# A change to a kernel

A Trainium2 kernel in Tile. Each change is traced through the code before it is run; then its result is given, and at the end why.

## The inputs

From the reference program:

~~~python
kernel_name = 'mk_conv_attn_hybrid_d2_conv_nhwc96_b0d37e'
~~~

The reference program's inputs, by name, type and shape:

~~~text
x: float32 [4, 64, 64, 96]
L0_conv_ln_gamma: float32 [96]
L0_conv_ln_beta: float32 [96]
L0_conv_W_in: float32 [96, 4896]
L0_conv_b_in: float32 [4896]
L0_conv_W_out: float32 [96, 96]
L0_conv_b_out: float32 [96]
L1_attn_Wqkv: float32 [96, 288]
L1_attn_bqkv: float32 [288]
L1_attn_Wff: float32 [96, 96]
L1_attn_bff: float32 [96]
L1_ffn_W1: float32 [384, 96]
L1_ffn_b1: float32 [384]
L1_ffn_W2: float32 [96, 384]
L1_ffn_b2: float32 [96]
~~~

## The kernel

This version passes the check below. Lines that stand in the diff are not repeated here, as marked.

~~~python
from contextlib import ExitStack
import concourse.bass as bass
import concourse.tile as tile
from concourse import mybir
from concourse.masks import make_identity
from concourse._compat import with_exitstack
F32 = mybir.dt.float32
F32R = mybir.dt.float32r
F16 = mybir.dt.float16
F8 = mybir.dt.float8e5
AF = mybir.ActivationFunctionType
ALU = mybir.AluOpType
AX = mybir.AxisListType
P = 128
B, H, W, C = 4, 64, 64, 96
L = H * W
S = 16
CA = C + 1
# ... lines 19 to 26 stand in the diff
D = C // HEADS
# ... lines 28 to 33 stand in the diff
    tc: tile.TileContext,
    x: bass.AP,
    ln_gamma: bass.AP,
    ln_beta: bass.AP,
    w_in: bass.AP,
    b_in: bass.AP,
    w_out: bass.AP,
    b_out: bass.AP,
    wqkv: bass.AP,
    bqkv: bass.AP,
    wff: bass.AP,
    bff: bass.AP,
    w1: bass.AP,
    b1: bass.AP,
    w2: bass.AP,
    b2: bass.AP,
    out: bass.AP,
):
    nc = tc.nc
    PSUM = bass.MemoryType.PSUM
# ... lines 54 to 72 stand in the diff
        load_x(0, i)
    ident = const.tile([P, P], F32, name="ident")
    make_identity(nc, ident)
    ones = const.tile([P, P], F32, name="ones")
    nc.gpsimd.memset(ones, 1.0)
    mhalf = const.tile([P, G], F32, name="mhalf")
    nc.gpsimd.memset(mhalf, -0.5)
    fold = const.tile([P, 32], F32, name="fold")
# ... lines 81 to 90 stand in the diff
        out=hmask, in_=hmask, compare_op=ALU.is_ge, fill=0.0, base=0,
        pattern=[[-D, HEADS], [0, D]], channel_multiplier=1,
    )
    nc.gpsimd.affine_select(
        out=hmask, in_=hmask, compare_op=ALU.is_ge, fill=0.0, base=D - 1,
        pattern=[[D, HEADS], [0, D]], channel_multiplier=-1,
    )
    gam = const.tile([C, 1], F32, name="gam")
    nc.scalar.dma_start(gam, ln_gamma.unsqueeze(1))
    bet = const.tile([C, 1], F32, name="bet")
    nc.scalar.dma_start(bet, ln_beta.unsqueeze(1))
    prologue = ExitStack()
    stage = prologue.enter_context(tc.tile_pool(name="stage", bufs=1))
    def split_weights(dst, src, lo_engine):
        nc.scalar.copy(dst[0:C, 0], src)
        lo_engine.tensor_tensor(dst[0:C, 1], src, dst[0:C, 0].bitcast(F32), ALU.subtract)
        v = dst.bitcast(F32)
        nc.sync.dma_start(v[C:P, 0], v[64:C, 0])
# ... lines 109 to 114 stand in the diff
        nc.scalar.dma_start(b_dug[:, k : k + 1], b_in[k * C : (k + 1) * C].unsqueeze(1))
# ... lines 116 to 123 stand in the diff
        row = stage.tile([1, C * S], F32, tag="row", name=f"row_{c0}")
        nc.scalar.dma_start(row, b_in[c0 : c0 + C * S].unsqueeze(0))
        rowp = stage.tile([1, NCG, S, 32], F32, tag="rowp", name=f"rowp_{c0}")
        nc.gpsimd.tensor_copy(rowp, row.rearrange("k (g c s) -> k g s c", g=NCG, s=S))
        per_cg = []
        for cg in range(NCG):
            t = const.tile([P, 3, NSH * P], F32R, tag=f"w{k}{cg}", name=f"w{k}{cg}")
            src = raw[:, cg * 32 * S : (cg + 1) * 32 * S].rearrange("k (c s) -> k s c", s=S)
            split_weights(
                t.rearrange("k n (s c) -> k n s c", s=S), src, nc.vector if cg % 2 else nc.gpsimd
            )
# ... lines 135 to 146 stand in the diff
    nc.scalar.dma_start(w_o[C:CA, :], b_out.unsqueeze(0))
    w_qkv = const.tile([CA, 3 * C], F32, name="w_qkv")
    nc.scalar.dma_start(w_qkv[0:C, :], wqkv)
    nc.scalar.dma_start(w_qkv[C:CA, :], bqkv.unsqueeze(0))
    w_ff = const.tile([C, C], F32, name="w_ff")
    nc.scalar.dma_start(w_ff, wff)
# ... lines 153 to 159 stand in the diff
    nc.scalar.dma_start(kvff[C:CA, :], bff.unsqueeze(0))
    w1_q = const.tile([C, HID], F8, name="w1_q")
    w2_q = const.tile([P, NK, C], F8, name="w2_q")
    b1_q = const.tile([P, NK], F32, name="b1_q")
    b2_q = const.tile([P, C], F32, name="b2_q")
    w1_sb = stage.tile([P, NK, C], F32, name="w1_sb")
# ... lines 166 to 173 stand in the diff
    nc.vector.tensor_copy(w1_q, w1_ps, saturate=False)
# ... lines 175 to 181 stand in the diff
    nc.vector.tensor_copy(b1_q, b1_8)
    b2_sb = stage.tile([P, C], F32, name="b2_sb")
    nc.scalar.dma_start(b2_sb, b2.partition_broadcast(P))
    b2_8 = stage.tile([P, C], F8, name="b2_8")
    nc.vector.tensor_copy(b2_8, b2_sb, saturate=False)
# ... lines 187 to 471 stand in the diff
    "L1_ffn_b1", "L1_ffn_W2", "L1_ffn_b2",
]
_OUTS = [((B, H, W, C), "float32")]
def kernel(**inputs):
    import numpy as _np
    import concourse.bacc as _bacc
    import concourse.tile as _tile
    from concourse import mybir as _mybir
    from concourse.bass_utils import run_bass_kernel_spmd as _run
    nc = _bacc.Bacc("TRN2", target_bir_lowering=False, num_devices=1)
    arrays, args = {}, []
    for name in _INS:
        a = _np.ascontiguousarray(inputs[name])
        arrays[f"in_{name}_dram"] = a
        args.append(nc.dram_tensor(f"in_{name}_dram", a.shape, _mybir.dt.from_np(a.dtype), kind="ExternalInput").ap())
    for i, (shape, dtype) in enumerate(_OUTS):
        dt = _mybir.dt.from_np(_np.dtype(dtype))
        args.append(nc.dram_tensor(f"out_{i}_dram", shape, dt, kind="ExternalOutput").ap())
    with _tile.TileContext(nc) as tc:
        conv_attn_hybrid_kernel(tc, *args)
    r = _run(nc, [arrays], core_ids=[0])
    got = tuple(r.results[0][f"out_{i}_dram"] for i in range(len(_OUTS)))
    return got[0]
~~~

## The check

Each version is built for the chip and then run in the instruction-level simulator with its race detector on. The run must end, and the outputs must be finite and agree with the reference within bounds. A version can fail by a data race, a semaphore race, a deadlock, NaN or inf, wrong values, a read of memory that it has not written, or a refusal by the build. The simulator fills memory that was never written with NaN and refuses most reads of bytes that still belong to an earlier tile. Tile gives a tile its slot at its first write; tiles of one tag take their slots in the order in which the code first writes them, while other ready work may be reordered; a deadlock over slots is found when the kernel is built.

## Change 1, to the kernel above

~~~diff
--- before.py
+++ after.py
@@ -19,8 +19,10 @@
 J = 4
 TC = P * J
 NCH = L // TC
+N = B * NCH
 NCG = C // 32
 NSH = S // 4
+NT = NCG * NSH
 G = 32
 GR = C // G
 HEADS = 6
@@ -28,6 +30,10 @@
 HID = 4 * C
 NK = HID // P
 A0, B0, C0 = 3 * C, 3 * C + C * S, 3 * C + 2 * C * S
+FRONT = -22
+GN0, GN_EVERY = 22, 6
+FFN0 = 15
+DRAIN_EVERY = 2
 @with_exitstack
 def conv_attn_hybrid_kernel(
     ctx: ExitStack,
@@ -54,19 +60,19 @@
     const = ctx.enter_context(tc.tile_pool(name="const", bufs=1))
     big = ctx.enter_context(tc.tile_pool(name="big", bufs=2))
     small = ctx.enter_context(tc.tile_pool(name="small", bufs=4))
-    pab = ctx.enter_context(tc.tile_pool(name="pab", bufs=3, space=PSUM))
-    pc = ctx.enter_context(tc.tile_pool(name="pc", bufs=2, space=PSUM))
-    pm = ctx.enter_context(tc.tile_pool(name="pm", bufs=2, space=PSUM))
-    pg = ctx.enter_context(tc.tile_pool(name="pg", bufs=1, space=PSUM))
+    psum = ctx.enter_context(tc.tile_pool(name="psum", bufs=1, space=PSUM))
+    BANKS = {"A": 2, "B": 1, "C": 1, "Y": 1, "M": 2, "G": 1}
+    def bank(tag, shape, name):
+        return psum.tile(shape, F32, tag=tag, name=name, bufs=BANKS[tag])
     x_v = x.rearrange("b h w c -> b (h w c)").rearrange(
-        "b (i p j c) -> b i p j c", i=NCH, p=P, j=J
+        "b (i j p c) -> b i p j c", i=NCH, p=P, j=J
     )
     out_v = out.rearrange("b h w c -> b (h w c)").rearrange(
-        "b (i p j c) -> b i p j c", i=NCH, p=P, j=J
+        "b (i j p c) -> b i p j c", i=NCH, p=P, j=J
     )
     xt = {}
     def load_x(b, i):
-        t = big.tile([P, J, C], F32, tag="x", name=f"x_{b}_{i}", bufs=2 * NCH + 2)
+        t = big.tile([P, J, C], F32, tag="x", name=f"x_{b}_{i}", bufs=2 * NCH + 5)
         nc.sync.dma_start(t, x_v[b, i])
         xt[b, i] = t
     for i in range(NCH):
@@ -81,10 +87,6 @@
     nc.gpsimd.tensor_tensor(fold, ident[:, 0:32], ident[:, 32:64], ALU.add)
     nc.gpsimd.tensor_tensor(fold, fold, ident[:, 64:96], ALU.add)
     nc.gpsimd.tensor_tensor(fold, fold, ident[:, 96:128], ALU.add)
-    sel = const.tile([P, NCG, C], F32, name="sel")
-    nc.gpsimd.memset(sel, 0.0)
-    for cg in range(NCG):
-        nc.gpsimd.tensor_copy(sel[:, cg, cg * 32 : (cg + 1) * 32], fold)
     hmask = const.tile([C, HEADS, D], F32, name="hmask")
     nc.gpsimd.memset(hmask, D ** -0.5)
     nc.gpsimd.affine_select(
@@ -109,6 +111,22 @@
         nc.sync.dma_start(v[C:P, 1], v[64:C, 1])
         nc.sync.dma_start(v[0:64, 2], v[0:64, 0])
         nc.sync.dma_start(v[64:P, 2], v[0:64, 1])
+    def split_rows(xs, xl, lo):
+        nc.sync.dma_start(xl[0:64, :].bitcast(F32), lo[0:64, :].bitcast(F32))
+        nc.sync.dma_start(xl[64:P, :].bitcast(F32), lo[0:64, :].bitcast(F32))
+        nc.sync.dma_start(xs[C:P, :].bitcast(F32), lo[64:C, :].bitcast(F32))
+    def project(ps, wt, split):
+        xs, xl = split
+        for n, mv in enumerate((xs, xs, xl)):
+            nc.tensor.matmul(ps, lhsT=wt[:, n], rhs=mv, start=(n == 0), stop=(n == 2))
+    bets = stage.tile([P, 2], F32R, name="bets")
+    betl = stage.tile([P, 2], F32R, name="betl")
+    betlo = stage.tile([C, 2], F32R, name="betlo")
+    nc.scalar.copy(bets[0:C, :], bet.to_broadcast([C, 2]))
+    nc.vector.tensor_tensor(
+        betlo, bet.to_broadcast([C, 2]), bets[0:C, :].bitcast(F32), ALU.subtract
+    )
+    split_rows(bets, betl, betlo)
     w_dug = const.tile([P, 3, 3 * C], F32R, name="w_dug")
     b_dug = const.tile([C, 3], F32, name="b_dug")
     for k in range(3):
@@ -116,8 +134,13 @@
     raw = stage.tile([C, A0], F32, name="raw0")
     nc.scalar.dma_start(raw, w_in[:, 0:A0])
     split_weights(w_dug, raw, nc.vector)
+    bias_ps = bank("M", [P, 3, NCG, NSH, 2], "bias_ps")
+    dug_ps = bank("Y", [C, 3, 2], "dug_ps")
+    for k in range(3):
+        project(dug_ps[:, k], w_dug[:, :, k * C : (k + 1) * C], (bets, betl))
+    nc.vector.tensor_tensor(b_dug, b_dug, dug_ps[:, :, 0], ALU.add)
     w_bac, b_bac = [], const.tile([P, 3, NCG, NSH], F32, name="b_bac")
-    bias_ps = pm.tile([P, 3, NCG, NSH], F32, tag="pm", name="bias_ps")
+    brow_ps = bank("C", [P, 3, NCG, NSH], "brow_ps")
     for k, c0 in enumerate((B0, A0, C0)):
         raw = stage.tile([C, C * S], F32, name=f"raw_{c0}")
         nc.scalar.dma_start(raw, w_in[:, c0 : c0 + C * S])
@@ -135,12 +158,14 @@
             per_cg.append(t)
             for sh in range(NSH):
                 nc.tensor.matmul(
-                    bias_ps[:, k, cg, sh : sh + 1],
+                    brow_ps[:, k, cg, sh : sh + 1],
                     lhsT=rowp[:, cg, sh * 4 : (sh + 1) * 4, :].rearrange("k s c -> k (s c)"),
                     rhs=ones[0:1, 0:1], start=True, stop=True,
                 )
+                project(bias_ps[:, k, cg, sh], t[:, :, sh * P : (sh + 1) * P], (bets, betl))
         w_bac.append(per_cg)
-    nc.vector.tensor_copy(b_bac, bias_ps)
+    nc.vector.tensor_copy(b_bac, brow_ps)
+    nc.vector.tensor_tensor(b_bac, b_bac, bias_ps[:, :, :, :, 0], ALU.add)
     w_b, w_a, w_c = w_bac
     w_o = const.tile([CA, C], F32, name="w_o")
     nc.scalar.dma_start(w_o[0:C, :], w_out)
@@ -153,7 +178,7 @@
     w_qt = const.tile([CA, CA], F32, name="w_qt")
     nc.gpsimd.memset(w_qt[C:CA, :], 0.0)
     nc.gpsimd.memset(w_qt[C:CA, C:CA], 1.0)
-    t_ps = pm.tile([C, CA], F32, tag="pm", name="wq_ps")
+    t_ps = bank("A", [C, CA], "wq_ps")
     nc.tensor.transpose(t_ps, w_qkv[:, 0:C], ident[:CA, :CA])
     nc.vector.tensor_copy(w_qt[0:C, :], t_ps)
     kvff = const.tile([CA, C], F32, name="kvff")
@@ -166,8 +191,8 @@
     nc.scalar.dma_start(w1_sb, w1.rearrange("(m p) k -> p m k", p=P))
     w2_sb = stage.tile([C, HID], F32, name="w2_sb")
     nc.scalar.dma_start(w2_sb, w2)
-    w1_ps = pm.tile([C, HID], F32, tag="pm", name="w1_ps")
-    w2_ps = pm.tile([P, NK, C], F32, tag="pm", name="w2_ps")
+    w1_ps = bank("A", [C, HID], "w1_ps")
+    w2_ps = bank("B", [P, NK, C], "w2_ps")
     for m in range(NK):
         nc.tensor.transpose(w1_ps[:, m * P : (m + 1) * P], w1_sb[:, m, :], ident)
         nc.tensor.transpose(w2_ps[:, m, :], w2_sb[:, m * P : (m + 1) * P], ident[:C, :C])
@@ -175,7 +200,7 @@
     nc.vector.tensor_copy(w2_q, w2_ps, saturate=False)
     b1_sb = stage.tile([NK, P], F32, name="b1_sb")
     nc.scalar.dma_start(b1_sb, b1.rearrange("(m p) -> m p", p=P))
-    b1_ps = pm.tile([P, NK], F32, tag="pm", name="b1_ps")
+    b1_ps = bank("A", [P, NK], "b1_ps")
     nc.tensor.transpose(b1_ps, b1_sb, ident[:NK, :NK])
     b1_8 = stage.tile([P, NK], F8, name="b1_8")
     nc.vector.tensor_copy(b1_8, b1_ps, saturate=False)
@@ -187,285 +212,471 @@
     nc.vector.tensor_copy(b2_q, b2_8)
     prologue.close()
     work = ctx.enter_context(tc.tile_pool(name="work", bufs=2))
-    yg_t, xa_t = [], []
+    yg = const.tile([CA, TC], F32, name="yg")
+    nc.gpsimd.memset(yg[C:CA, :], 1.0)
+    xa_t = []
     for r in range(2):
-        t = const.tile([CA, TC], F32, tag=f"yg{r}", name=f"yg{r}")
-        nc.gpsimd.memset(t[C:CA, :], 1.0)
-        yg_t.append(t)
         t = const.tile([P, J, CA], F32, tag=f"xa{r}", name=f"xa{r}")
         nc.gpsimd.memset(t[:, :, C:CA], 1.0)
         xa_t.append(t)
+    acc = bank("G", [P, 512], "acc")
+    gram_ps = acc[0:CA, 0:CA]
+    gs_ps = acc[0:1, 128:512]
+    gq_ps = acc[32:33, 128:512]
+    nc.vector.memset(acc, 0.0)
     def rsqrt(dst, var, eps):
         nc.gpsimd.tensor_scalar(dst, var, eps, None, ALU.add)
         nc.gpsimd.tensor_tensor(dst, dst, mhalf[:, : dst.shape[1]], ALU.pow)
-    def layer_norm(dst, src, eps, nm):
-        st = small.tile([P, J, 6], F32, tag="st", name=f"st_{nm}")
-        mv = small.tile([P, J, 2], F32, tag="mv", name=f"mv_{nm}")
-        for j in range(J):
-            nc.vector.bn_stats(st[:, j, :], src[:, j, :])
-        for j in range(J):
-            nc.vector.bn_aggr(mv[:, j, :], st[:, j, :])
-        rstd = small.tile([P, J], F32, tag="rstd", name=f"rstd_{nm}")
-        rsqrt(rstd, mv[:, :, 1], eps)
-        for j in range(J):
-            nc.vector.tensor_scalar(
-                dst[:, j, 0:C], src[:, j, :], mv[:, j, 0:1], rstd[:, j : j + 1],
-                ALU.subtract, ALU.mult,
-            )
+    class LayerNorm:
+        def __init__(self, eps, nm):
+            self.eps, self.nm = eps, nm
+        def stats(self, src):
+            st = small.tile([P, J, 6], F32, tag="st", name=f"st_{self.nm}")
+            self.mv = small.tile([P, J, 2], F32, tag="mv", name=f"mv_{self.nm}")
+            for j in range(J):
+                nc.vector.bn_stats(st[:, j, :], src[:, j, :])
+            for j in range(J):
+                nc.vector.bn_aggr(self.mv[:, j, :], st[:, j, :])
+        def rstd(self):
+            self.r = small.tile([P, J], F32, tag="rstd", name=f"rstd_{self.nm}")
+            rsqrt(self.r, self.mv[:, :, 1], self.eps)
+        def apply(self, dst, src):
+            nmr = small.tile([P, J], F32, tag="nmr", name=f"nmr_{self.nm}")
+            nc.vector.scalar_tensor_tensor(
+                nmr, self.mv[:, :, 0], -1.0, self.r, ALU.mult, ALU.mult
+            )
+            for j in range(J):
+                nc.scalar.activation(
+                    dst[:, j, 0:C], src[:, j, :], AF.Identity,
+                    bias=nmr[:, j : j + 1], scale=self.r[:, j : j + 1],
+                )
+        def apply_vector(self, dst, src):
+            for j in range(J):
+                nc.vector.tensor_scalar(
+                    dst[:, j, 0:C], src[:, j, :], self.mv[:, j, 0:1], self.r[:, j : j + 1],
+                    ALU.subtract, ALU.mult,
+                )
     gnm, gnr = {}, {}
     inv_n = 1.0 / (L * GR)
+    def by_group(t):
+        return t.unsqueeze(1).unsqueeze(3).to_broadcast([P, J, G, GR])
+    def grouped(t):
+        return t.rearrange("p j (g r) -> p j g r", r=GR)
     def group_sum(ps, dst):
         nc.vector.tensor_reduce(
             dst, ps.rearrange("p (j g r) -> p g j r", j=J, g=G), AX.XY, ALU.add
         )
-    def gn_mean(b):
-        ps = pm.tile([P, J * C], F32, tag="pm", name=f"gns_{b}")
+    def flat(t):
+        return t.rearrange("p j c -> p (j c)")
+    def gn_first():
+        b = 0
+        ps = bank("M", [P, J * C], "gns")
         for i in range(NCH):
             nc.tensor.matmul(
-                ps, lhsT=ones, rhs=xt[b, i].rearrange("p j c -> p (j c)"),
-                start=(i == 0), stop=(i == NCH - 1),
-            )
-        m = small.tile([P, G], F32, tag="gnm", name=f"gnm_{b}", bufs=2)
+                ps, lhsT=ones, rhs=flat(xt[b, i]), start=(i == 0), stop=(i == NCH - 1)
+            )
+        m = small.tile([P, G], F32, tag="gnm", name="gnm_0", bufs=2)
         group_sum(ps, m)
         nc.vector.tensor_scalar_mul(m, m, inv_n)
         gnm[b] = m
-    def gn_var(b):
-        ps = pm.tile([P, J * C], F32, tag="pm", name=f"gnq_{b}")
+        ps = bank("M", [P, J * C], "gnq")
         for i in range(NCH):
-            t = big.tile([P, J, C], F32, tag="gn", name=f"gv_{b}_{i}")
-            nc.gpsimd.tensor_tensor(
-                t.rearrange("p j (g r) -> p j g r", r=GR),
-                xt[b, i].rearrange("p j (g r) -> p j g r", r=GR),
-                gnm[b].unsqueeze(1).unsqueeze(3).to_broadcast([P, J, G, GR]),
-                ALU.subtract,
-            )
+            t = work.tile([P, J, C], F32, tag="xc", name=f"xc_{b}_{i}", bufs=1)
+            nc.gpsimd.tensor_tensor(grouped(t), grouped(xt[b, i]), by_group(m), ALU.subtract)
             sq = work.tile([P, J * C], F32, tag="sq", name=f"sq_{b}_{i}", bufs=1)
-            nc.scalar.activation(sq, t.rearrange("p j c -> p (j c)"), AF.Square)
+            nc.scalar.activation(sq, flat(t), AF.Square)
             nc.tensor.matmul(ps, lhsT=ones, rhs=sq, start=(i == 0), stop=(i == NCH - 1))
-        v = small.tile([P, G], F32, tag="gnv", name=f"gnv_{b}", bufs=2)
+        v = small.tile([P, G], F32, tag="gnv", name="gnv_0", bufs=2)
         group_sum(ps, v)
         nc.vector.tensor_scalar_mul(v, v, inv_n)
-        r = small.tile([P, G], F32, tag="gnr", name=f"gnr_{b}", bufs=2)
+        r = small.tile([P, G], F32, tag="gnr", name="gnr_0", bufs=2)
         rsqrt(r, v, 1e-5)
         gnr[b] = r
-    def conv_front(b, i):
-        t = big.tile([P, J, C], F32, tag="gn", name=f"gn_{b}_{i}")
-        nc.gpsimd.tensor_tensor(
-            t.rearrange("p j (g r) -> p j g r", r=GR),
-            xt[b, i].rearrange("p j (g r) -> p j g r", r=GR),
-            gnm[b].unsqueeze(1).unsqueeze(3).to_broadcast([P, J, G, GR]),
-            ALU.subtract,
-        )
-        nc.gpsimd.tensor_tensor(
-            t.rearrange("p j (g r) -> p j g r", r=GR),
-            t.rearrange("p j (g r) -> p j g r", r=GR),
-            gnr[b].unsqueeze(1).unsqueeze(3).to_broadcast([P, J, G, GR]),
-            ALU.mult,
-        )
-        layer_norm(t, t, 1e-3, f"c_{b}_{i}")
-        ps = pm.tile([C, J, P], F32, tag="pm", name=f"xnt_ps_{b}_{i}")
-        for j in range(J):
-            nc.tensor.transpose(ps[:, j, :], t[:, j, :], ident)
-        xn = work.tile([C, TC], F32, tag="xn", name=f"xn_{b}_{i}", bufs=1)
-        nc.scalar.activation(
-            xn.rearrange("c (p j) -> c j p", j=J), ps, AF.Identity, bias=bet, scale=gam
-        )
-        xs = work.tile([P, TC], F32R, tag="xs", name=f"xs_{b}_{i}")
-        lo = work.tile([C, TC], F32R, tag="lo", name=f"lo_{b}_{i}", bufs=1)
-        xl = work.tile([P, TC], F32R, tag="xl", name=f"xl_{b}_{i}")
-        nc.scalar.copy(xs[0:C, :], xn)
-        nc.vector.tensor_tensor(lo, xn, xs[0:C, :].bitcast(F32), ALU.subtract)
-        nc.sync.dma_start(xl[0:64, :].bitcast(F32), lo[0:64, :].bitcast(F32))
-        nc.sync.dma_start(xl[64:P, :].bitcast(F32), lo[0:64, :].bitcast(F32))
-        nc.sync.dma_start(xs[C:P, :].bitcast(F32), lo[64:C, :].bitcast(F32))
-        split[b, i] = xs, xl
-    split, rep = {}, {}
-    gate, ysum, state = {}, {}, {}
-    def project(pool, tag, nm, b, i, wt, m):
-        xs, xl = split[b, i]
-        ps = pool.tile([m, TC], F32, tag=tag, name=f"{nm}_{b}_{i}")
-        for n, mv in enumerate((xs, xs, xl)):
-            nc.tensor.matmul(ps, lhsT=wt[:, n], rhs=mv, start=(n == 0), stop=(n == 2))
-        return ps
-    def conv_gate(b, i):
-        d_ps = project(pab, "pab", "dps", b, i, w_dug[:, :, 2 * C :], C)
-        d = work.tile([C, TC], F32, tag="d", name=f"d_{b}_{i}", bufs=1)
-        nc.scalar.activation(d, d_ps, AF.Identity, bias=b_dug[:, 2:3])
-        u_ps = project(pab, "pab", "ups", b, i, w_dug[:, :, 0:C], C)
-        du = work.tile([C, TC], F32, tag="du", name=f"du_{b}_{i}", bufs=1)
-        nc.vector.scalar_tensor_tensor(du, u_ps, b_dug[:, 0:1], d, ALU.add, ALU.mult)
-        ps = project(pab, "pab", "gps", b, i, w_dug[:, :, C : 2 * C], C)
-        g = work.tile([C, TC], F32, tag="gate", name=f"gate_{b}_{i}")
-        nc.scalar.activation(g, ps, AF.Sigmoid, bias=b_dug[:, 1:2])
-        gate[b, i] = g
-        for cg in range(NCG):
-            for nm, src in (("d4", d), ("du4", du)):
-                t = work.tile([P, TC], F32, tag=nm, name=f"{nm}_{b}_{i}_{cg}", bufs=4)
-                for s in range(4):
-                    nc.sync.dma_start(t[s * 32 : (s + 1) * 32, :], src[cg * 32 : (cg + 1) * 32, :])
-                rep[nm, b, i, cg] = t
-    def conv_main(b, i, cg):
-        nm = f"{b}_{i}_{cg}"
-        d4, du4 = rep.pop(("d4", b, i, cg)), rep.pop(("du4", b, i, cg))
-        def proj(pool, wt, sh, n, tag):
-            return project(pool, tag, f"{n}{sh}_{cg}", b, i, wt[cg][:, :, sh * P : (sh + 1) * P], P)
-        bu = []
-        for sh in range(NSH):
-            b_ps = proj(pab, w_b, sh, "bps", "pab")
-            t = work.tile([P, TC], F32, tag="bu", name=f"bu{sh}_{nm}", bufs=4)
-            nc.scalar.activation(t, b_ps, AF.Identity, bias=b_bac[:, 0, cg, sh : sh + 1])
-            nc.gpsimd.tensor_tensor(t, t, du4, ALU.mult)
-            bu.append(t)
-        st = state.get((b, cg))
-        st_new = small.tile([P, NSH], F32, tag=f"state{cg}", name=f"state_{nm}", bufs=2)
-        ys = work.tile([P, TC], F32, tag="ys", name=f"ys_{nm}", bufs=4)
-        ch = []
-        for sh in range(NSH):
-            a_ps = proj(pab, w_a, sh, "aps", "pab")
-            da = work.tile([P, TC], F32, tag="da", name=f"da{sh}_{nm}")
+    steps = {}
+    def at(step, fn, *args):
+        steps.setdefault(step, []).append((fn, args))
+    def group_norm(b, s0):
+        v = {}
+        def first():
+            v["c_ps"] = bank("M", [P, J * C], f"gnc_ps_{b}")
+            nc.tensor.matmul(v["c_ps"], lhsT=ones, rhs=flat(xt[b, 0]), start=True, stop=True)
+        def centre():
+            v["c"] = small.tile([P, G], F32, tag="gnc", name=f"gnc_{b}", bufs=2)
+            group_sum(v["c_ps"], v["c"])
+            nc.vector.tensor_scalar_mul(v["c"], v["c"], 1.0 / (TC * GR))
+            nc.vector.memset(acc[0:33, 128:512], 0.0)
+        def sub(n):
+            t = work.tile([P, J, C], F32, tag="xc", name=f"xc_{b}_{n}", bufs=1)
+            nc.gpsimd.tensor_tensor(grouped(t), grouped(xt[b, n]), by_group(v["c"]), ALU.subtract)
+            v["t"] = t
+        def square(n):
+            sq = work.tile([P, J * C], F32, tag="sq", name=f"sq_{b}_{n}", bufs=1)
+            nc.scalar.activation(sq, flat(v["t"]), AF.Square)
+            v["sq"] = sq
+        def sums(n):
+            last = n == NCH - 1
+            nc.tensor.matmul(
+                gs_ps, lhsT=ones[:, 0:1], rhs=flat(v["t"]), start=False, stop=last,
+                skip_group_check=True,
+            )
+            nc.tensor.matmul(
+                gq_ps, lhsT=ones[:, 0:1], rhs=v["sq"], start=False, stop=last,
+                skip_group_check=True,
+            )
+        def reduce():
+            t = small.tile([1, 2 * G], F32, tag="gsq", name=f"gsq_{b}", bufs=2)
+            group_sum(gs_ps, t[:, 0:G])
+            group_sum(gq_ps, t[:, G : 2 * G])
+            v["s"] = t
+        def spread():
+            v["m_ps"] = bank("M", [P, 2, G], f"gnm_ps_{b}")
+            nc.tensor.matmul(
+                v["m_ps"].rearrange("p k g -> p (k g)"), lhsT=ones[0:1, :], rhs=v["s"],
+                start=True, stop=True,
+            )
+        def moments():
+            m = small.tile([P, G], F32, tag="gnm", name=f"gnm_{b}", bufs=2)
+            w = small.tile([P, G], F32, tag="gnv", name=f"gnv_{b}", bufs=2)
+            dm = small.tile([P, G], F32, tag="gnd", name=f"gnd_{b}", bufs=2)
+            nc.vector.tensor_scalar_mul(dm, v["m_ps"][:, 0, :], inv_n)
+            nc.vector.tensor_tensor(m, dm, v["c"], ALU.add)
+            nc.vector.tensor_tensor(dm, dm, dm, ALU.mult)
             nc.vector.scalar_tensor_tensor(
-                da, a_ps, b_bac[:, 1, cg, sh : sh + 1], d4, ALU.add, ALU.mult
-            )
-            h = work.tile([P, TC], F32, tag="h", name=f"h{sh}_{nm}", bufs=3)
+                w, v["m_ps"][:, 1, :], inv_n, dm, ALU.mult, ALU.subtract
+            )
+            gnm[b], v["w"] = m, w
+        def root():
+            gnr[b] = small.tile([P, G], F32, tag="gnr", name=f"gnr_{b}", bufs=2)
+            rsqrt(gnr[b], v["w"], 1e-5)
+        at(s0 + GN0 - 6, first)
+        at(s0 + GN0 - 5, centre)
+        for n in range(NCH):
+            at(s0 + GN0 + GN_EVERY * n - 8, load_x, b, n)
+            at(s0 + GN0 + GN_EVERY * n, sub, n)
+            at(s0 + GN0 + GN_EVERY * n + 1, square, n)
+            at(s0 + GN0 + GN_EVERY * n + 2, sums, n)
+        e = s0 + GN0 + GN_EVERY * (NCH - 1) + 3
+        at(e, reduce)
+        at(e + 1, spread)
+        at(e + 2, moments)
+        at(e + 3, root)
+    split, rep, gate = {}, {}, {}
+    def front(b, i, s0):
+        nm = f"{b}_{i}"
+        v, ln = {}, LayerNorm(1e-3, f"c_{nm}")
+        def centre():
+            v["t"] = big.tile([P, J, C], F32, tag="z", name=f"z_{nm}")
+            nc.gpsimd.tensor_tensor(
+                grouped(v["t"]), grouped(xt[b, i]), by_group(gnm[b]), ALU.subtract
+            )
+        def scale():
+            nc.gpsimd.tensor_tensor(
+                grouped(v["t"]), grouped(v["t"]), by_group(gnr[b]), ALU.mult
+            )
+        def transpose():
+            v["ps"] = bank("M", [C, TC], f"xnt_ps_{nm}")
+            for j in range(J):
+                nc.tensor.transpose(v["ps"][:, j * P : (j + 1) * P], v["t"][:, j, :], ident)
+        def high():
+            v["xs"] = work.tile([P, TC], F32R, tag="xs", name=f"xs_{nm}")
+            nc.scalar.activation(v["xs"][0:C, :], v["ps"], AF.Copy, scale=gam)
+        def low():
+            lo = work.tile([C, TC], F32R, tag="lo", name=f"lo_{nm}", bufs=1)
+            v["xl"] = work.tile([P, TC], F32R, tag="xl", name=f"xl_{nm}")
+            nc.vector.scalar_tensor_tensor(
+                lo, v["ps"], gam, v["xs"][0:C, :].bitcast(F32), ALU.mult, ALU.subtract
+            )
+            split_rows(v["xs"], v["xl"], lo)
+            split[b, i] = v["xs"], v["xl"]
+        def copies(tag, src):
+            for cg in range(NCG):
+                t = work.tile([P, TC], F32, tag=tag, name=f"{tag}_{nm}_{cg}", bufs=5)
+                for q in range(4):
+                    nc.sync.dma_start(t[q * 32 : (q + 1) * 32, :], src[cg * 32 : (cg + 1) * 32, :])
+                rep[tag, b, i, cg] = t
+        def proj(k):
+            ps = v["ps"] = bank("M", [C, TC], f"dug{k}_ps_{nm}")
+            project(ps, w_dug[:, :, k * C : (k + 1) * C], split[b, i])
+        def d_out():
+            v["d"] = work.tile([C, TC], F32, tag="d", name=f"d_{nm}", bufs=1)
+            nc.scalar.activation(v["d"], v["ps"], AF.Identity, bias=b_dug[:, 2:3])
+            copies("d4", v["d"])
+        def du_out():
+            du = work.tile([C, TC], F32, tag="du", name=f"du_{nm}", bufs=1)
+            nc.vector.scalar_tensor_tensor(
+                du, v["ps"], b_dug[:, 0:1], v["d"], ALU.add, ALU.mult
+            )
+            copies("du4", du)
+        def gate_out():
+            gate[b, i] = work.tile([C, TC], F32, tag="gate", name=f"gate_{nm}")
+            nc.scalar.activation(gate[b, i], v["ps"], AF.Sigmoid, bias=b_dug[:, 1:2])
+        s = s0 + FRONT
+        at(s, centre)
+        at(s + 1, scale)
+        at(s + 5, lambda: ln.stats(v["t"]))
+        at(s + 6, ln.rstd)
+        at(s + 7, lambda: ln.apply(v["t"], v["t"]))
+        at(s + 10, transpose)
+        at(s + 11, high)
+        at(s + 11, low)
+        at(s + 14, proj, 2)
+        at(s + 15, d_out)
+        at(s + 15, proj, 0)
+        at(s + 16, du_out)
+        at(s + 16, proj, 1)
+        at(s + 17, gate_out)
+    state = {}
+    class Tile:
+        def __init__(self, k):
+            self.g, r = divmod(k, NT)
+            self.sh, self.cg = divmod(r, NCG)
+            self.b, self.i = divmod(self.g, NCH)
+            self.nm = f"{self.b}_{self.i}_{self.sh}_{self.cg}"
+            self.cols = slice(self.sh * P, (self.sh + 1) * P)
+        def proj(self, tag, wt):
+            ps = bank(tag, [P, TC], f"{tag}ps_{self.nm}")
+            project(ps, wt[self.cg][:, :, self.cols], split[self.b, self.i])
+            return ps
+        def bias(self, k):
+            return b_bac[:, k, self.cg, self.sh : self.sh + 1]
+        def b_proj(self):
+            self.b_ps = self.proj("B", w_b)
+        def b_copy(self):
+            self.bu = work.tile([P, TC], F32, tag="bu", name=f"bu_{self.nm}", bufs=4)
+            nc.scalar.activation(self.bu, self.b_ps, AF.Identity, bias=self.bias(0))
+        def b_mul(self):
+            nc.gpsimd.tensor_tensor(
+                self.bu, self.bu, rep["du4", self.b, self.i, self.cg], ALU.mult
+            )
+        def a_proj(self):
+            self.a_ps = self.proj("A", w_a)
+        def a_mul(self):
+            nc.vector.scalar_tensor_tensor(
+                self.a_ps, self.a_ps, self.bias(1), rep["d4", self.b, self.i, self.cg],
+                ALU.add, ALU.mult,
+            )
+        def scan(self):
+            self.h = work.tile([P, TC], F32, tag="h", name=f"h_{self.nm}", bufs=3)
             nc.vector.tensor_tensor_scan(
-                h, da, bu[sh], 0.0 if st is None else st[:, sh : sh + 1], ALU.mult, ALU.add
-            )
-            if i < NCH - 1:
-                nc.scalar.copy(st_new[:, sh : sh + 1], h[:, TC - 1 : TC])
-            c_ps = proj(pc, w_c, sh, "cps", "pc")
-            t = work.tile([P, TC], F32, tag="ch", name=f"ch{sh}_{nm}", bufs=3)
+                self.h, self.a_ps, self.bu,
+                0.0 if self.i == 0 else state[self.sh, self.cg], ALU.mult, ALU.add,
+            )
+        def keep(self):
+            if self.i < NCH - 1:
+                st = small.tile(
+                    [P, 1], F32, tag=f"state{self.sh}{self.cg}", name=f"state_{self.nm}", bufs=2
+                )
+                nc.scalar.copy(st, self.h[:, TC - 1 : TC])
+                state[self.sh, self.cg] = st
+        def c_proj(self):
+            self.c_ps = self.proj("C", w_c)
+        def c_mul(self):
+            self.ch = work.tile([P, TC], F32, tag="ch", name=f"ch_{self.nm}", bufs=6)
             nc.vector.scalar_tensor_tensor(
-                t, c_ps, b_bac[:, 2, cg, sh : sh + 1], h, ALU.add, ALU.mult
-            )
-            ch.append(t)
-            if sh:
-                nc.gpsimd.tensor_tensor(ys, ch[0] if sh == 1 else ys, t, ALU.add)
-        state[b, cg] = st_new
-        ysum[b, i, cg] = ys
-    gram, xat = {}, {}
-    def conv_tail(b, i):
-        y_ps = pm.tile([C, TC], F32, tag="pm", name=f"y_ps_{b}_{i}")
+                self.ch, self.c_ps, self.bias(2), self.h, ALU.add, ALU.mult
+            )
+    tiles = {}
+    y_ps = {}
+    def state_sum(b, i, sh):
+        g = b * NCH + i
+        if sh == 0:
+            y_ps[g] = bank("Y", [C, TC], f"y_ps_{b}_{i}")
         for cg in range(NCG):
             nc.tensor.matmul(
-                y_ps, lhsT=sel[:, cg, :], rhs=ysum.pop((b, i, cg)),
-                start=(cg == 0), stop=(cg == NCG - 1),
-            )
-        yg = yg_t[(b * NCH + i) % 2]
-        nc.vector.tensor_tensor(yg[0:C, :], y_ps, gate.pop((b, i)), ALU.mult)
-        yg_v = yg.rearrange("c (p j) -> c j p", j=J)
-        o_ps = pm.tile([P, J, C], F32, tag="pm", name=f"o_ps_{b}_{i}")
-        for j in range(J):
-            nc.tensor.matmul(o_ps[:, j, :], lhsT=yg_v[:, j, :], rhs=w_o, start=True, stop=True)
+                y_ps[g][cg * 32 : (cg + 1) * 32, :], lhsT=fold,
+                rhs=tiles.pop(g * NT + NCG * sh + cg).ch,
+                start=(sh == 0), stop=(sh == NSH - 1),
+                tile_position=(0, 32 * cg), skip_group_check=True,
+            )
+    xat = {}
+    def tail(b, i, s0):
+        nm = f"{b}_{i}"
+        v, ln = {}, LayerNorm(1e-5, f"a_{nm}")
+        t, xa = xt[b, i], xa_t[i % 2]
+        def gated():
+            nc.vector.tensor_tensor(
+                yg[0:C, :], y_ps.pop(b * NCH + i), gate.pop((b, i)), ALU.mult
+            )
+        def project_out():
+            ps = v["ps"] = bank("M", [P, J, C], f"o_ps_{nm}")
+            for j in range(J):
+                nc.tensor.matmul(
+                    ps[:, j, :], lhsT=yg[:, j * P : (j + 1) * P], rhs=w_o, start=True, stop=True
+                )
+        def residual():
+            nc.vector.tensor_tensor(t, v["ps"], t, ALU.add)
+        def gram():
+            ps = v["ps"] = bank("M", [CA, J, P], f"xat_ps_{nm}")
+            for j in range(J):
+                nc.tensor.transpose(ps[:, j, :], xa[:, j, :], ident)
+            for j in range(J):
+                nc.tensor.matmul(
+                    gram_ps, lhsT=xa[:, j, :], rhs=xa[:, j, :], start=False,
+                    stop=(i == NCH - 1 and j == J - 1), skip_group_check=True,
+                )
+        def keep():
+            xat[b, i] = big.tile([CA, J, P], F32, tag="xat", name=f"xat_{nm}", bufs=NCH + 2)
+            nc.scalar.copy(xat[b, i], v["ps"])
+        at(s0 + 1, gated)
+        at(s0 + 2, project_out)
+        at(s0 + 3, residual)
+        at(s0 + 4, lambda: ln.stats(t))
+        at(s0 + 5, ln.rstd)
+        at(s0 + 6, lambda: ln.apply(xa, t))
+        at(s0 + 7, gram)
+        at(s0 + 8, keep)
+    rmat = {}
+    def attn_matrix(b, s0):
+        v = {}
+        def gram_out():
+            v["g"] = work.tile([CA, CA], F32, tag="g_sb", name=f"g_sb_{b}", bufs=1)
+            nc.vector.tensor_copy(v["g"], gram_ps)
+            nc.vector.memset(gram_ps, 0.0)
+        def mm(shape, nm, lhsT, rhs):
+            v["ps"] = bank("M", shape, f"{nm}_ps_{b}")
+            nc.tensor.matmul(v["ps"], lhsT=lhsT, rhs=rhs, start=True, stop=True)
+        def gk():
+            mm([CA, C], "gk", v["g"], w_qkv[:, C : 2 * C])
+            v["gk"] = work.tile([CA, C], F32, tag="gk", name=f"gk_{b}", bufs=1)
+            nc.vector.tensor_copy(v["gk"], v["ps"])
+        def kv():
+            mm([C, C], "kv", w_qkv[:, 2 * C : 3 * C], v["gk"])
+            v["kv"] = work.tile([C, C], F32, tag="kv", name=f"kv_{b}", bufs=1)
+            nc.vector.tensor_tensor(
+                v["kv"], v["ps"], hmask.rearrange("p h d -> p (h d)"), ALU.mult
+            )
+        def ff():
+            mm([C, C], "f", v["kv"], w_ff)
+            nc.vector.tensor_copy(kvff[0:C, :], v["ps"])
+        def r():
+            mm([CA, C], "r", w_qt, kvff)
+            rmat[b] = work.tile([CA, C], F32, tag="rmat", name=f"rmat_{b}")
+            nc.vector.tensor_copy(rmat[b], v["ps"])
+        for n, fn in enumerate((gram_out, gk, kv, ff, r)):
+            at(s0 + 8 + n, fn)
+    def ffn(b, i, s0, drain):
+        nm = f"{b}_{i}"
+        v, ln = {}, LayerNorm(1e-5, f"f_{nm}")
         t = xt[b, i]
-        nc.vector.tensor_tensor(t, o_ps, t, ALU.add)
-        xa = xa_t[(b * NCH + i) % 2]
-        layer_norm(xa, t, 1e-5, f"a_{b}_{i}")
-        if i == 0:
-            gram[b] = pg.tile([CA, CA], F32, tag="gram", name=f"gram_{b}")
-        for j in range(J):
+        def attention():
+            ps = v["ps"] = bank("A" if drain else "M", [P, J, C], f"a_ps_{nm}")
+            xa = xat.pop((b, i))
+            for j in range(J):
+                nc.tensor.matmul(
+                    ps[:, j, :], lhsT=xa[:, j, :], rhs=rmat[b], start=True, stop=True
+                )
+        def residual():
+            nc.vector.tensor_tensor(t, v["ps"], t, ALU.add)
+        def apply():
+            v["xn"] = work.tile([P, J, C], F32, tag="xn2", name=f"xn2_{nm}", bufs=1)
+            (ln.apply_vector if drain else ln.apply)(v["xn"], t)
+        def transpose():
+            ps = bank("B" if drain else "M", [C, TC], f"xq_ps_{nm}")
+            for j in range(J):
+                nc.tensor.transpose(ps[:, j * P : (j + 1) * P], v["xn"][:, j, :], ident)
+            v["xq"] = work.tile([C, TC], F8, tag="xq", name=f"xq_{nm}")
+            nc.scalar.activation(v["xq"], ps, AF.Copy, saturate=False)
+        def hidden(m):
+            v["h", m] = bank(("C", "Y", "M")[m] if drain else "M", [P, TC], f"h_ps{m}_{nm}")
             nc.tensor.matmul(
-                gram[b], lhsT=xa[:, j, :], rhs=xa[:, j, :],
-                start=(i == 0 and j == 0), stop=(i == NCH - 1 and j == J - 1),
-            )
-        ps = pm.tile([CA, J, P], F32, tag="pm", name=f"xat_ps_{b}_{i}")
-        for j in range(J):
-            nc.tensor.transpose(ps[:, j, :], xa[:, j, :], ident)
-        xt_ = big.tile([CA, J, P], F32, tag="xat", name=f"xat_{b}_{i}", bufs=NCH + 1)
-        nc.scalar.copy(xt_, ps)
-        xat[b, i] = xt_
-    rmat = {}
-    def attn_matrix(b):
-        g_sb = work.tile([CA, CA], F32, tag="g_sb", name=f"g_sb_{b}", bufs=1)
-        nc.vector.tensor_copy(g_sb, gram.pop(b))
-        t_ps = pm.tile([CA, C], F32, tag="pm", name=f"gk_ps_{b}")
-        nc.tensor.matmul(t_ps, lhsT=g_sb, rhs=w_qkv[:, C : 2 * C], start=True, stop=True)
-        gk = work.tile([CA, C], F32, tag="gk", name=f"gk_{b}", bufs=1)
-        nc.vector.tensor_copy(gk, t_ps)
-        kv_ps = pm.tile([C, C], F32, tag="pm", name=f"kv_ps_{b}")
-        nc.tensor.matmul(kv_ps, lhsT=w_qkv[:, 2 * C : 3 * C], rhs=gk, start=True, stop=True)
-        kv = work.tile([C, C], F32, tag="kv", name=f"kv_{b}", bufs=1)
-        nc.vector.tensor_tensor(kv, kv_ps, hmask.rearrange("p h d -> p (h d)"), ALU.mult)
-        f_ps = pm.tile([C, C], F32, tag="pm", name=f"f_ps_{b}")
-        nc.tensor.matmul(f_ps, lhsT=kv, rhs=w_ff, start=True, stop=True)
-        nc.vector.tensor_copy(kvff[0:C, :], f_ps)
-        r_ps = pm.tile([CA, C], F32, tag="pm", name=f"r_ps_{b}")
-        nc.tensor.matmul(r_ps, lhsT=w_qt, rhs=kvff, start=True, stop=True)
-        r = work.tile([CA, C], F32, tag="rmat", name=f"rmat_{b}")
-        nc.vector.tensor_copy(r, r_ps)
-        rmat[b] = r
-    def attn_ffn(b, i):
-        nm = f"{b}_{i}"
-        t = xt.pop((b, i))
-        xa = xat.pop((b, i))
-        a_ps = pm.tile([P, J, C], F32, tag="pm", name=f"a_ps_{nm}")
-        for j in range(J):
-            nc.tensor.matmul(a_ps[:, j, :], lhsT=xa[:, j, :], rhs=rmat[b], start=True, stop=True)
-        nc.vector.tensor_tensor(t, a_ps, t, ALU.add)
-        xn = work.tile([P, J, C], F32, tag="xn2", name=f"xn2_{nm}", bufs=1)
-        layer_norm(xn, t, 1e-5, f"f_{nm}")
-        ps = pm.tile([C, J, P], F32, tag="pm", name=f"xq_ps_{nm}")
-        for j in range(J):
-            nc.tensor.transpose(ps[:, j, :], xn[:, j, :], ident)
-        xq = work.tile([C, J * P], F8, tag="xq", name=f"xq_{nm}")
-        nc.scalar.activation(xq, ps.rearrange("c j p -> c (j p)"), AF.Copy, saturate=False)
-        hr = work.tile([P, NK, TC], F16, tag="hr", name=f"hr_{nm}", bufs=1)
+                v["h", m], lhsT=w1_q[:, m * P : (m + 1) * P], rhs=v["xq"], start=True, stop=True
+            )
+        def relu(m):
+            if m == 0:
+                v["hq"] = work.tile([P, NK, TC], F8, tag="hq", name=f"hq_{nm}", bufs=1)
+            h16 = work.tile([P, TC], F16, tag="h16", name=f"h16_{m}_{nm}")
+            nc.scalar.copy(h16, v["h", m])
+            hr = work.tile([P, TC], F16, tag="hr", name=f"hr_{m}_{nm}")
+            nc.gpsimd.tensor_scalar(
+                hr, h16, b1_q[:, m : m + 1], 0.0, ALU.add, ALU.max
+            )
+            v["hr", m] = hr
+        def quant(m):
+            nc.scalar.activation(v["hq"][:, m, :], v["hr", m], AF.Copy, saturate=False)
+        def project_out():
+            ps = v["ps"] = bank("M", [P, J, C], f"y2_ps_{nm}")
+            for j in range(J):
+                for m in range(NK):
+                    nc.tensor.matmul(
+                        ps[:, j, :], lhsT=v["hq"][:, m, j * P : (j + 1) * P], rhs=w2_q[:, m, :],
+                        start=(m == 0), stop=(m == NK - 1),
+                    )
+        def round_out():
+            v["y16"] = work.tile([P, J, C], F16, tag="y16", name=f"y16_{nm}", bufs=1)
+            nc.scalar.copy(v["y16"], v["ps"])
+        def bias_out():
+            v["yb"] = work.tile([P, J, C], F16, tag="yb", name=f"yb_{nm}", bufs=1)
+            nc.gpsimd.tensor_tensor(
+                v["yb"], v["y16"], b2_q.unsqueeze(1).to_broadcast([P, J, C]), ALU.add
+            )
+        def store():
+            o = work.tile([P, J, C], F32, tag="o", name=f"o_{nm}", bufs=1)
+            nc.gpsimd.tensor_tensor(o, t, v["yb"], ALU.add)
+            nc.sync.dma_start(out_v[b, i], o)
+        at(s0, attention)
+        at(s0 + 1, residual)
+        at(s0 + 2, lambda: ln.stats(t))
+        at(s0 + 3, ln.rstd)
+        at(s0 + 4, apply)
+        at(s0 + 5, transpose)
         for m in range(NK):
-            h_ps = pm.tile([P, TC], F32, tag="pm", name=f"h_ps{m}_{nm}")
-            nc.tensor.matmul(
-                h_ps, lhsT=w1_q[:, m * P : (m + 1) * P], rhs=xq, start=True, stop=True
-            )
-            h16 = work.tile([P, TC], F16, tag="h16", name=f"h16_{m}_{nm}")
-            nc.scalar.copy(h16, h_ps)
-            nc.vector.tensor_scalar(
-                hr[:, m, :], h16, b1_q[:, m : m + 1], 0.0, ALU.add, ALU.max
-            )
-        hq = work.tile([P, NK, TC], F8, tag="hq", name=f"hq_{nm}", bufs=1)
-        nc.scalar.activation(hq, hr, AF.Copy, saturate=False)
-        y_ps = pm.tile([P, J, C], F32, tag="pm", name=f"y2_ps_{nm}")
-        for j in range(J):
-            for m in range(NK):
-                nc.tensor.matmul(
-                    y_ps[:, j, :], lhsT=hq[:, m, j * P : (j + 1) * P], rhs=w2_q[:, m, :],
-                    start=(m == 0), stop=(m == NK - 1),
-                )
-        y16 = work.tile([P, J, C], F16, tag="y16", name=f"y16_{nm}", bufs=1)
-        nc.scalar.copy(y16, y_ps)
-        yb = work.tile([P, J, C], F16, tag="yb", name=f"yb_{nm}", bufs=1)
-        nc.vector.tensor_tensor(
-            yb, y16, b2_q.unsqueeze(1).to_broadcast([P, J, C]), ALU.add
-        )
-        o = work.tile([P, J, C], F32, tag="o", name=f"o_{nm}", bufs=1)
-        nc.gpsimd.tensor_tensor(o, t, yb, ALU.add)
-        nc.sync.dma_start(out_v[b, i], o)
-    gn_mean(0)
-    gn_var(0)
-    conv_front(0, 0)
-    conv_gate(0, 0)
-    N = B * NCH
-    for g in range(N + NCH):
-        b, i = divmod(g, NCH)
-        if g < N:
-            conv_main(b, i, 0)
-        if 1 <= g <= N:
-            conv_tail(*divmod(g - 1, NCH))
-            if i == 0:
-                attn_matrix(b - 1)
-        if b + 1 < B and i == NCH - 2:
-            gn_mean(b + 1)
-        if g < N:
-            conv_main(b, i, 1)
-        if b >= 1:
-            attn_ffn(b - 1, i)
+            at(s0 + 6 + m, hidden, m)
+            at(s0 + 7 + m, relu, m)
+            at(s0 + 8 + m, quant, m)
+        at(s0 + 11, project_out)
+        at(s0 + 12, round_out)
+        at(s0 + 13, bias_out)
+        at(s0 + 14, store)
+    gn_first()
+    K = N * NT
+    for b in range(B):
+        for i in range(NCH):
+            s0 = (b * NCH + i) * NT
+            front(b, i, s0)
+            for sh in range(NSH):
+                at(s0 + NCG * (sh + 1), state_sum, b, i, sh)
+            at(s0 + NT, tail, b, i, s0 + NT)
+            if b < B - 1:
+                at(s0 + NCH * NT + FFN0, ffn, b, i, s0 + NCH * NT + FFN0, False)
+            else:
+                e = K + FFN0 + DRAIN_EVERY * i
+                at(e, ffn, b, i, e, True)
         if b + 1 < B:
-            for n in range(0 if i == 0 else i + 2, min(i + 3, NCH)):
-                load_x(b + 1, n)
-            if i == NCH - 2:
-                gn_var(b + 1)
-        if g + 1 < N:
-            conv_front(*divmod(g + 1, NCH))
-            conv_gate(*divmod(g + 1, NCH))
-        if g < N:
-            conv_main(b, i, 2)
+            group_norm(b + 1, b * NCH * NT)
+        at((b + 1) * NCH * NT, attn_matrix, b, (b + 1) * NCH * NT)
+    def call(step):
+        todo = steps.get(step, [])
+        n = 0
+        while n < len(todo):
+            fn, args = todo[n]
+            fn(*args)
+            n += 1
+    with tc.manual_schedule():
+        s = FRONT
+        while s < K or any(q >= s for q in steps):
+            for k in (s, s + 1, s + 2):
+                if 0 <= k < K and k not in tiles:
+                    tiles[k] = Tile(k)
+            if 0 <= s + 1 < K:
+                tiles[s + 1].a_proj()
+            if 0 <= s < K:
+                tiles[s].c_proj()
+            if 0 < s <= K:
+                last.keep()
+            if 0 <= s + 1 < K:
+                tiles[s + 1].b_mul()
+            if 0 <= s < K:
+                last = tiles[s]
+                last.scan()
+            if 0 <= s + 1 < K:
+                tiles[s + 1].a_mul()
+            if 0 <= s < K:
+                last.c_mul()
+            call(s)
+            if 0 <= s + 2 < K:
+                tiles[s + 2].b_proj()
+                tiles[s + 2].b_copy()
+            s += 1
 _INS = [
     "x", "L0_conv_ln_gamma", "L0_conv_ln_beta", "L0_conv_W_in", "L0_conv_b_in", "L0_conv_W_out",
     "L0_conv_b_out", "L1_attn_Wqkv", "L1_attn_bqkv", "L1_attn_Wff", "L1_attn_bff", "L1_ffn_W1",
~~~

### Trace

1. The diff in order.
 - Constants: NT = 12, N = 32, FRONT = -22, GN0 = 22, FFN0 = 15.
 - PSUM pools become one pool with tags A2, B1, C1, Y1, M2, G1.
 - x/out views change to `(i j p c)`; x has 21 bufs; `sel` goes.
 - `split_rows`/`project` are added, and beta goes into the biases through `bets`, `betl`, `betlo`.
 - Prologue PSUM tiles are re-tagged.
 - One `yg`; `acc` in bank G holds gram, gs and gq, zeroed by memset.
 - The body becomes step closures run under `tc.manual_schedule()`.

2. PSUM count: 2+1+1+1+2+1 = 8 banks. The widest tiles, [P,512] F32, are 2 KiB, one bank each.

3. Beta fold. `bets[0:C]` is written by ACT, rows 96:128 by `split_rows`, and `betl[0:64]`, `betl[64:P]` by two DMAs, so all 128 rows exist before `project`. Its three products match the split weights: hi·hi plus hi·lo for rows 64..95, then the low weights, then `xl` for rows 0..63. `high` applies only gamma, so W·beta is owed to the biases. `b_dug` and `b_bac` receive column 0 of the products. Each 3-matmul group in `bias_ps` closes before the next start, and `brow_ps` has another bank. Values agree.

4. Token order. With `(i j p c)`, token = j*128+p, and transposes write `ps[:, j*P:(j+1)*P]`, so columns are in time order for the scan. `yg[:, j*P:...]` returns to the same layout and `out_v` matches.

5. Bank G. Gram uses columns 0:97; gs is partition 0 and gq partition 32, columns 128:512. No matmul there has start. The Trainium skill (PSUM) says memset to 0 with no `first_mm` gives the same answer with bits set or clear. `gram_out` copies, then zeroes, at X+8, where X = 96(b+1); the last gram matmul is at X+7 and the next at X+19. gs/gq are zeroed at s0+17, summed at 24..66 and reduced at 67. The arithmetic q/n - dm² about centre c is right, and gnm = dm + c. Gram's output columns are disjoint from those of gs and gq, which lie in different quadrants, so per-quadrant bits do no harm.

6. `state_sum`: `fold` maps partition s*32+c to c. Outputs sit at partitions 0, 32, 64, matching `tile_position=(0, 32 * cg)`. Start clears only the written quadrant, so three open groups in one bank stay apart. Y is allocated at s0+3, last added at s0+12, read by `gated` at s0+13, next allocated at s0+15.

7. Front for i: z at -22, transpose -12, high/low -11, then proj 2 at -8. At -7 `d_out` precedes `proj, 0`; at -6 `du_out` precedes `proj, 1`, so `v["ps"]` is not lost. For batch b+1, centre runs at 74 of the previous batch, after moments 69 and root 70. xs for g+1 is written at s0+1; g-1 was last read at s0-1. Two slots suffice.

8. x slots. x_2_5 is allocation 21, loaded at 140; x_0_0 is last read by store at 125. x_3_7 is allocation 31, loaded at 248; x_1_2 ends at 245. xat with 10 slots: allocated at 12g+20, the owner ten back freed at 12g-9. Gate: a slot is retaken at s0+19, read at s0+13.

9. Can the two M slots lock? At step X+12 with b=1 (204) the list is xnt transpose, r, then relu(2). `hidden(2)` wrote at 203. The r matmul needs the slot of h2, freed by an ACT copy written later in the code. Likewise at X+16 (b≥1), gnc comes while attention and dug2 are held. Does a cycle exist? The ACT copy of h2 depends on an earlier PE matmul, not on r, and r's reader is on DVE, so ACT does not stand behind r. For gnc, the freeing `residual` is on DVE and needs only the attention matmul already issued. PE waits, the other queue moves. The slot graph has no cycle if queues keep their order independently.

10. The same pattern in d4: 5 slots, three per tile group. The third copy at s0-7 waits for `a_mul` of tile s0-3, emitted at s0-4. SP waits; that DVE work needs PE and older d4 only. du4 waits for Pool `b_mul` of tile s0-3, whose inputs exist. `du_out` needs proj 0, not the blocked DMA. In the drain, hq(i+1) at e+10 waits for project_out(i) at e+11; quant(2) of i stands before it on ACT, and the PE work between needs copies from e+9 (hidden2 in M, hidden0 in C) or an earlier DVE residual (attention in A). No cycle.

11. Other rotations. A: tile s+1 written while s is held; s-1 was scanned. B is copied at once. C is multiplied in its step. ch peaks at four of six. bu peaks at no more than three of four. mv peaks at two of four. Drain tags A, B, C, Y are free of conv tiles after K+1. `tiles.pop` removes only indices below s, so none is rebuilt.

12. Operand rules. `a_mul`, `scan`, `low`, `c_mul`, `moments` each take one PSUM tensor, the rest SBUF. Pool touches only SBUF: relu adds on `h16`, not PSUM. PSUM writes by engines are F32. gq is read from partition 32 into partition 0, both quadrant starts. `AF.Copy` with `scale=gam` is an affine scale of the engine.

13. SBUF bytes. const about 69,700; big 21*1536 + 2*1536 + 10*2048 = 55,808; work about 81,830; small 3,328. Sum about 210,700 against about 208 KiB. It fits with about 2 KB left. The stage pool is closed before work and is smaller.

14. Weighing. Values, bits and lifetimes close. The riskiest new access is the M slot taken by r at step 204 before relu(2) is written in code order; the line that closes it is `nc.scalar.copy(h16, v["h", m])`, on an ACT queue that does not depend on r. The remaining doubt is how the manual schedule treats a slot freed by later code. Forecast: a pass.

Verdict before the run: it passes the check (chance of passing: 73 in 100).

### Result

The version passed the check. It also gave the right result on a Trainium2 chip.

## Why change 1 passed

A near version deadlocked:

~~~text
DeadlockException: Deadlock detected!
Tile xq_ps_0_4_6530 (needed by I-6531, InstMatmult from kernel.py::577) is waiting for a slot of tag 'M' of pool 'psum' (bufs=2); all of that tag's slots are held by gnm_ps0_2_6524, gnm_ps1_2_6526.
If the tiles on a line above must be live at the same time, raise bufs= for their tag or give some of them another tag.
  line 702, in kernel: with _tile.TileContext(nc) as tc:
~~~

From that version to this one:

~~~diff
--- before.py
+++ after.py
@@ -325,24 +325,23 @@
             )
         def reduce():
-            t = small.tile([33, G], F32, tag="gsq", name=f"gsq_{b}", bufs=2)
-            group_sum(gs_ps, t[0:1, :])
-            group_sum(gq_ps, t[32:33, :])
+            t = small.tile([1, 2 * G], F32, tag="gsq", name=f"gsq_{b}", bufs=2)
+            group_sum(gs_ps, t[:, 0:G])
+            group_sum(gq_ps, t[:, G : 2 * G])
             v["s"] = t
         def spread():
-            v["m_ps"] = []
-            for k in range(2):
-                r = slice(32 * k, 32 * k + 1)
-                ps = bank("M", [P, G], f"gnm_ps{k}_{b}")
-                nc.tensor.matmul(ps, lhsT=ones[r, :], rhs=v["s"][r, :], start=True, stop=True)
-                v["m_ps"].append(ps)
+            v["m_ps"] = bank("M", [P, 2, G], f"gnm_ps_{b}")
+            nc.tensor.matmul(
+                v["m_ps"].rearrange("p k g -> p (k g)"), lhsT=ones[0:1, :], rhs=v["s"],
+                start=True, stop=True,
+            )
         def moments():
             m = small.tile([P, G], F32, tag="gnm", name=f"gnm_{b}", bufs=2)
             w = small.tile([P, G], F32, tag="gnv", name=f"gnv_{b}", bufs=2)
             dm = small.tile([P, G], F32, tag="gnd", name=f"gnd_{b}", bufs=2)
-            nc.vector.tensor_scalar_mul(dm, v["m_ps"][0], inv_n)
+            nc.vector.tensor_scalar_mul(dm, v["m_ps"][:, 0, :], inv_n)
             nc.vector.tensor_tensor(m, dm, v["c"], ALU.add)
             nc.vector.tensor_tensor(dm, dm, dm, ALU.mult)
             nc.vector.scalar_tensor_tensor(
-                w, v["m_ps"][1], inv_n, dm, ALU.mult, ALU.subtract
+                w, v["m_ps"][:, 1, :], inv_n, dm, ALU.mult, ALU.subtract
             )
             gnm[b], v["w"] = m, w
~~~

The tightest place is tag "M", with two banks shared by front, tail, GroupNorm, the attention matrix and FFN. At step 164, `spread` of batch 2 is the first to claim a bank of tag "M". Then comes `transpose` of `ffn(0, 4)`, whose closures are appended only when `ffn` is called at step 159. `moments` reads the spread result at 165.

The near version's `spread` took both banks, `gnm_ps0_2` and `gnm_ps1_2`, which are the holders that the message names. `xq_ps_0_4` then asked for a third. Its transposes head the PE queue. At 165, `tiles[s + 1].a_mul()` stands before `moments` on VectorE, because `call(s)` comes after it. That `a_mul` needs the `a_proj` issued behind the blocked transposes, so the cycle closes. The message names the slots; this queue path is likely, traced from code.

`bank("M", [P, 2, G], f"gnm_ps_{b}")` takes one bank, filled by one matmul. The other bank, used by `xat_ps` at 163, is freed by tail's `keep`, which precedes the transpose in step 164. Hence `xq_ps` gets it.

Rule, from code and message: where no other slot of the tag comes free, a slot's last reader must not sit behind work on its own queue that needs the blocked matmul. A reader later in code order on another queue is harmless if neither it nor the work ahead of it there needs the blocked matmul, directly or through a further queue: `r` at 204 waits for `relu(2)`, and ScalarE has nothing blocked in between.

The trace in hindsight. The forecast was right. Step 9 decided it with a sound test, whether the freeing queue depends on the blocked matmul, but applied it to two meetings only. It never visited 164, where `spread` and the FFN transpose meet, so "The slot graph has no cycle" was asserted rather than traced.

Step 9 is false in "X+16 (b≥1)": with its own X = 96(b+1), the meeting falls at 112 and 208, so b is 0 and 1.

Step 14 weighs `r` at 204 as "the riskiest new access" without having looked at the pair at 164, where the near version, whose `spread` took two banks, deadlocked.

The result settles the doubt about slots freed by later code, and that the SBUF total, about 2 KB under the limit, fits.

To carry over. When a hand-ordered schedule shares a small PSUM tag, list each step's claims in run order, deferred closures included, and check that the freeing reader does not queue behind work needing the blocked matmul. Count how many slots a single closure holds until the next step.
